# A change to a kernel

A Trainium2 kernel in Tile for eight cores. Each change is traced through the code before it is run; then its result is given, and at the end why.

## The reference

~~~python
import numpy as np
import jax
import jax.numpy as jnp
def _softmax(x, axis=-1):
    return jax.nn.softmax(x, axis=axis)
def _gelu(x):
    return jax.nn.gelu(x, approximate=True)
def _silu(x):
    return jax.nn.silu(x)
def _sigmoid(x):
    return jax.nn.sigmoid(x)
def _layernorm(x, axis=-1, eps=1e-5):
    m = jnp.mean(x, axis=axis, keepdims=True)
    v = jnp.var(x, axis=axis, keepdims=True)
    return (x - m) / jnp.sqrt(v + eps)
def _scatter_add(tgt, idx, src, axis=0):
    return tgt.at[idx].add(src)
def _segment_sum(src, seg, n):
    return jax.ops.segment_sum(src, seg, n)
kernel_name = 'mk_conv_preact_d1_conv_nhwc64_9be2af'
def setup_float32(seed: int = 0):
    np.random.seed(seed)
    _w = jnp.asarray
    def _rec_inputs():
        import jax
        import jax.numpy as jnp
        _gk = jax.random.key(0)
        x = -0.0001246 + 0.9999 * jax.random.normal(jax.random.fold_in(_gk, 1), (8192, 9, 9, 64), jnp.float32)
        return x
    x = _rec_inputs()
    def _L0_conv_setup():
        import jax, jax.numpy as jnp
        import numpy as np
        WS, STRIDE, GRID, HW = (3, 2, 4, 9)
        HEADS, HEAD_DIM, DIM = (4, 16, 64)
        INNER = HEADS * HEAD_DIM
        BATCH = 8192
        _RI = (np.arange(GRID) * STRIDE)[:, None] + np.arange(WS)[None, :]
        _coords = np.array([[x, y] for x in range(WS) for y in range(WS)])
        _REL = _coords[None, :, :] - _coords[:, None, :] + (WS - 1)
        key = jax.random.key(0)
        ks = jax.random.split(key, 6)
        return {'x': jax.random.normal(ks[0], (BATCH, HW, HW, DIM), jnp.float32), 'w_qkv': jax.random.normal(ks[1], (3 * INNER, DIM), jnp.float32) * 0.05, 'pos_embedding': jax.random.normal(ks[2], (2 * WS - 1, 2 * WS - 1), jnp.float32), 'w1': jax.random.normal(ks[3], (DIM // 2, INNER), jnp.float32) * 0.05, 'b1': jnp.zeros((DIM // 2,), jnp.float32), 'ln_g': jnp.ones((DIM // 2,), jnp.float32), 'ln_b': jnp.zeros((DIM // 2,), jnp.float32), 'w2': jax.random.normal(ks[4], (DIM, DIM // 2), jnp.float32) * 0.05, 'b2': jnp.zeros((DIM,), jnp.float32)}
    _L0_conv_all = _L0_conv_setup()
    _L0_conv_in = {k: v for k, v in _L0_conv_all.items() if k in ('w_qkv', 'pos_embedding', 'w1', 'b1', 'ln_g', 'ln_b', 'w2', 'b2', )}
    del _L0_conv_all
    return {
        "x": x,
        "L0_conv_w_qkv": _L0_conv_in["w_qkv"],
        "L0_conv_pos_embedding": _L0_conv_in["pos_embedding"],
        "L0_conv_w1": _L0_conv_in["w1"],
        "L0_conv_b1": _L0_conv_in["b1"],
        "L0_conv_ln_g": _L0_conv_in["ln_g"],
        "L0_conv_ln_b": _L0_conv_in["ln_b"],
        "L0_conv_w2": _L0_conv_in["w2"],
        "L0_conv_b2": _L0_conv_in["b2"],
    }
def reference_float32(x, L0_conv_w_qkv, L0_conv_pos_embedding, L0_conv_w1, L0_conv_b1, L0_conv_ln_g, L0_conv_ln_b, L0_conv_w2, L0_conv_b2):
    import jax
    import jax.numpy as jnp
    def _L0_conv_ref(x, w_qkv, pos_embedding, w1, b1, ln_g, ln_b, w2, b2):
        import jax, jax.numpy as jnp
        import numpy as np
        WS, STRIDE, GRID, HW = (3, 2, 4, 9)
        HEADS, HEAD_DIM, DIM = (4, 16, 64)
        INNER = HEADS * HEAD_DIM
        BATCH = 8192
        _RI = (np.arange(GRID) * STRIDE)[:, None] + np.arange(WS)[None, :]
        _coords = np.array([[x, y] for x in range(WS) for y in range(WS)])
        _REL = _coords[None, :, :] - _coords[:, None, :] + (WS - 1)
        b = x.shape[0]
        ri = jnp.asarray(_RI)
        rel0 = jnp.asarray(_REL[..., 0])
        rel1 = jnp.asarray(_REL[..., 1])
        qkv = jnp.einsum('bhwc,oc->bhwo', x, w_qkv)
        win = qkv[:, ri[:, None, :, None], ri[None, :, None, :], :]
        win = win.reshape(b, GRID * GRID, WS * WS, 3 * INNER)
        q, k, v = jnp.split(win, 3, axis=-1)
        def to_heads(t):
            return t.reshape(b, GRID * GRID, WS * WS, HEADS, HEAD_DIM).transpose(0, 3, 1, 2, 4)
        q, k, v = (to_heads(q), to_heads(k), to_heads(v))
        bias = pos_embedding[rel0, rel1]
        attn = jnp.einsum('bhwid,bhwjd->bhwij', q, k) * HEAD_DIM ** (-0.5) + bias
        attn = jax.nn.softmax(attn, axis=-1)
        out = jnp.einsum('bhwij,bhwjd->bhwid', attn, v)
        outf = out.transpose(0, 3, 1, 4, 2).reshape(b, WS * WS * INNER, GRID * GRID)
        tmp = outf.reshape(b, INNER, WS, WS, GRID, GRID).transpose(0, 4, 5, 2, 3, 1)
        canvas = jnp.zeros((b, HW, HW, INNER), out.dtype)
        canvas = canvas.at[:, ri[:, None, :, None], ri[None, :, None, :], :].add(tmp)
        h1 = jnp.einsum('bhwc,oc->bhwo', canvas, w1) + b1
        mu = jnp.mean(h1, -1, keepdims=True)
        var = jnp.var(h1, -1, keepdims=True)
        h1 = (h1 - mu) * jax.lax.rsqrt(var + 1e-05) * ln_g + ln_b
        h1 = jax.nn.gelu(h1, approximate=False)
        return jnp.einsum('bhwc,oc->bhwo', h1, w2) + b2
    def _gn(v, G=32, eps=1e-5):
        B_, H_, W_, C_ = v.shape
        g = v.reshape(B_, H_, W_, G, C_ // G)
        m = jnp.mean(g, axis=(1, 2, 4), keepdims=True)
        s = jnp.var(g, axis=(1, 2, 4), keepdims=True)
        return ((g - m) / jnp.sqrt(s + eps)).reshape(v.shape)
    def _ln_c(v, eps=1e-6):
        m = jnp.mean(v, axis=-1, keepdims=True)
        s = jnp.var(v, axis=-1, keepdims=True)
        return (v - m) / jnp.sqrt(s + eps)
    def _ln_t(v, eps=1e-5):
        m = jnp.mean(v, axis=-1, keepdims=True)
        s = jnp.var(v, axis=-1, keepdims=True)
        return (v - m) / jnp.sqrt(s + eps)
    def _to_tokens(v):
        B_, H_, W_, C_ = v.shape
        return v.reshape(B_, H_ * W_, C_)
    def _from_tokens(t, like):
        return t.reshape(like.shape)
    x = x + _L0_conv_ref(_gn(x), L0_conv_w_qkv, L0_conv_pos_embedding, L0_conv_w1, L0_conv_b1, L0_conv_ln_g, L0_conv_ln_b, L0_conv_w2, L0_conv_b2)
    return x
_drawn_inputs = setup_float32
def setup_float32(seed=0):
    import zlib
    import numpy as np
    out = dict(_drawn_inputs(seed))
    spreads = {'L0_conv_b1': (0.0, 0.1),
     'L0_conv_ln_g': (1.0, 0.2),
     'L0_conv_ln_b': (0.0, 0.442),
     'L0_conv_b2': (0.0, 0.1)}
    factors = {}
    for name, (base, spread) in spreads.items():
        noise = np.random.default_rng([zlib.crc32(name.encode()), seed]).standard_normal(out[name].shape)
        drawn = base * np.exp(spread * noise) if base else spread * noise
        out[name] = jnp.asarray(drawn.astype(out[name].dtype))
    for name, factor in factors.items():
        out[name] = (out[name] * factor).astype(out[name].dtype)
    return out
def setup_inputs():
    return {k: jnp.asarray(v).astype(jnp.bfloat16) for k, v in setup_float32(0).items()}
def reference(**inputs):
    out = reference_float32(**{k: v.astype(jnp.float32) for k, v in inputs.items()})
    return jax.tree.map(lambda v: v.astype(jnp.bfloat16), out)
~~~

## The kernel

This version passes the check below. Lines that stand in the diff are not repeated here, as marked.

~~~python
import numpy as np
import concourse.bass as bass
from concourse import mybir
from concourse.libnrt import PhysicalAddress
from concourse.replica_groups import get_dma_mask_from_physical, logical_to_physical_core_id
BF = mybir.dt.bfloat16
F32 = mybir.dt.float32
ACT = mybir.ActivationFunctionType
ALU = mybir.AluOpType
AX = mybir.AxisListType
NCORE = 8
T = 128
NT = 8
BLK = 32
SAFE_LO = 2.0 ** -40
SAFE_HI = 2.0 ** 60
BIAS_MAX = 40.0
def input_shard_spec():
    return {}
def _consts():
    c = {}
    c["ident"] = np.eye(128, dtype=np.float32)
    p = np.arange(128)
    sec, ch = p // 64, p % 64
    same = (ch[:, None] // 2 == ch[None, :] // 2).astype(np.float32)
    c["gsum0"] = same * (sec[:, None] == 0)
    c["gsum1"] = same
    blk = (p[:, None] // 32 == p[None, :] // 32).astype(np.float32)
    c["mean32"] = blk / 32.0
    c["cent32"] = np.eye(128, dtype=np.float32) - blk / 32.0
    z = np.zeros((108, 16, 64), np.float32)
    for m in range(16):
        for h in range(4):
            z[27 * h:27 * h + 27, m, 16 * h + m] = 1.0
    c["zden"] = z.reshape(108, 1024)
    oh = np.zeros((25, 36, 27), np.float32)
    mk = np.zeros((27, 36), np.float32)
    for gx in range(4):
        for r in range(3):
            for s in range(3):
                col = gx * 9 + r * 3 + s
                for rj in range(3):
                    for sj in range(3):
                        j = rj * 9 + 2 * gx + sj
                        oh[(rj - r + 2) * 5 + (sj - s + 2), col, j] = 1.0
                        mk[j, col] = 1.0
    c["oneh"] = oh.reshape(25, 972)
    c["wmask"] = mk
    w = np.zeros((128, 9, 2, 2, 2, 2), np.float32)
    for q in range(128):
        hd = q % 64
        for i in range(9):
            rs = (64 * i + hd) % 9
            r, s = rs // 3, rs % 3
            for dr in range(2):
                for ds in range(2):
                    yp, xp = r - 2 * dr, s - 2 * ds
                    if yp in (0, 1) and xp in (0, 1) and not (dr == 0 and r == 2) and not (ds == 0 and s == 2):
                        w[q, i, dr, ds, yp, xp] = 1.0
    c["w1mask"] = w.reshape(128, 144)
    return c
class K:
    pass
def _setup(tc, nc, ins, k, pool, spool, pp, dpool):
    cn = _consts()
    def const(name):
        a = cn[name]
        d = nc.inline_tensor(a, name="cst_" + name)
        t = pool.tile(list(a.shape), BF, name="c_" + name)
        nc.gpsimd.dma_start(out=t[:], in_=d[:, :])
        return t
    k.ident = const("ident")
    k.gsum0 = const("gsum0")
    k.gsum1 = const("gsum1")
    k.mean32 = const("mean32")
    cent = const("cent32")
    k.zden = const("zden")
    oneh = const("oneh")
    wmask = const("wmask")
    w1mask = const("w1mask")
    wq, w1, w2 = ins["L0_conv_w_qkv"], ins["L0_conv_w1"], ins["L0_conv_w2"]
    wqs = pool.tile([64, 3, 64], BF, name="wqs")
# ... lines 83 to 89 stand in the diff
        nc.vector.memset(wb[:], 0.0)
        nc.vector.tensor_copy(out=wb[0:64, 0:64], in_=pt[0:64, 0, 0:64])
        nc.vector.tensor_copy(out=wb[64:128, 64:128], in_=pt[64:128, 0, 0:64])
# ... lines 93 to 99 stand in the diff
    dr = dpool.tile([576, 32], BF, name="w1rep")
    nc.sync.dma_start(out=dr[:, :].rearrange("(c r) o -> c r o", r=9), in_=w1r[:])
    gt = pool.tile([128, 9, 32], BF, name="w1gat")
    for hf in range(2):
        nc.sync.dma_start(out=gt[64 * hf:64 * hf + 64], in_=dr[:, :].rearrange("(i p) o -> p i o", p=64))
    k.w4 = pool.tile([128, 9, 16, 32], BF, name="w4")
    for i in range(9):
        nc.vector.tensor_tensor(
            out=k.w4[:, i], in0=gt[:, i:i + 1, :].to_broadcast([128, 16, 32]),
            in1=w1mask[:, 16 * i:16 * i + 16, None].to_broadcast([128, 16, 32]), op=ALU.mult)
    w2s = pool.tile([64, 32], BF, name="w2s")
# ... lines 111 to 117 stand in the diff
        nc.vector.tensor_copy(out=k.w2bd[32 * cl:32 * cl + 32, 64 * cl:64 * cl + 64], in_=pt2[32 * cl:32 * cl + 32, 0, 0:64])
    vb = pool.tile([128, 3], BF, name="vb")
# ... lines 120 to 126 stand in the diff
    nc.vector.tensor_copy(out=k.vec[:, 1:3], in_=vb[:, 1:3])
    nc.vector.memset(k.vec[:, 3:4], 1e-5)
    k.b1c, k.lng, k.lnb, k.eps = (k.vec[:, j:j + 1] for j in range(4))
    k.b2 = pool.tile([128, 64], BF, name="b2")
# ... lines 131 to 137 stand in the diff
    k.biasv = pool.tile([27, 36], F32, name="biasv")
    nc.vector.tensor_copy(out=k.biasv[:], in_=pe[0:27, 0, 0:36])
    ef = pool.tile([27, 36], F32, name="ef")
    nc.scalar.activation(out=ef[:], in_=k.biasv[:], func=ACT.Exp)
    k.expb = pool.tile([108, 36], BF, name="expb")
    eb = pool.tile([27, 36], BF, name="eb")
    nc.vector.tensor_tensor(out=eb[:], in0=ef[:], in1=wmask[:], op=ALU.mult)
    for h in range(4):
        nc.sync.dma_start(out=k.expb[27 * h:27 * h + 27], in_=eb[:])
    k.safe = pool.tile([128, 144], F32, name="safe")
    nc.gpsimd.memset(k.safe[:], 1.0)
    k.kbd = []
    k.vbd = []
    k.xt = []
    for j in range(2):
        kb = pool.tile([128, 216 * 32 + 640], BF, name=f"kbd{j}")
        nc.gpsimd.memset(kb[:].bitcast(mybir.dt.uint32), 0)
        k.kbd.append(kb)
        vb_ = pool.tile([108, 2, 2, 4, 2, 64, 4], BF, name=f"vbd{j}")
        nc.vector.memset(vb_[:].rearrange("p a b c d e f -> p (a b c d e f)").bitcast(mybir.dt.uint32), 0)
        k.vbd.append(vb_)
        x_ = pool.tile([128, 64, T], BF, name=f"xt{j}")
        nc.gpsimd.memset(x_[:, 45:64].rearrange("p a b -> p (a b)").bitcast(mybir.dt.uint32), 0)
# ... lines 161 to 262 stand in the diff
                for gyy in range(2):
# ... lines 264 to 412 stand in the diff
    phys = logical_to_physical_core_id(arm.logical - rank, arm.node_id_4)
    pa = PhysicalAddress.from_phys(phys, node_id=arm.node_id_4)
    return rank, pa, get_dma_mask_from_physical(arm.pa.phys, phys)
def _mask_of(arm, rank):
    src = logical_to_physical_core_id(arm.logical - arm.logical % NCORE + rank, arm.node_id_4)
    dst = logical_to_physical_core_id(arm.logical - arm.logical % NCORE, arm.node_id_4)
    return get_dma_mask_from_physical(src, dst)
def _exchange(tc, nc, cc, j, obuf, recv, outf, last):
    for arm in tc.SwitchCoreId([mybir.EngineType.Pool]):
        rank, pa, mask = _chip_root(arm)
        if rank:
            if True:
                a, e = CHUNKS[j]
                cc.remote_dma(recv[j][rank - 1], obuf[j][:], remote_sem=cc.sems[j], pid=pa.pnc,
                              routing_id=pa.rid, dma_engine_mask=mask)
        else:
            if j == 0:
                cc.wait_entry_barrier(synchronizes=[recv[0][:]])
            for c in ([j - 1] if j else []) + ([j] if last else []):
                a, e = CHUNKS[c]
                inc = sum(bin(_mask_of(arm, r)).count("1") for r in range(1, NCORE))
                cc.wait_inc(cc.sems[c], inc, acquire=[recv[c][:]])
                for r in range(1, NCORE):
                    nc.gpsimd.dma_start(out=outf[r * NT * T + a * T:r * NT * T + e * T, :], in_=recv[c][r - 1])
def kernel(tc, ins, outs):
    from contextlib import ExitStack
    nc = tc.nc
    pid = nc.sync.partition_id()
    k = K()
    with ExitStack() as es, nc.allow_low_precision(reason="bf16 storage"):
        _pools(tc, es, k)
        x2 = ins["x"][:, :, :, :].rearrange("b h w c -> b (h w c)")
        outf = outs[0][:, :, :, :].rearrange("b h w c -> b (h w c)")
        pdr = es.enter_context(tc.tile_pool(name="pdr", bufs=1, space=bass.MemoryType.DRAM))
# ... lines 447 to 453 stand in the diff
            j = [c for c, (a, e) in enumerate(CHUNKS) if a <= t < e][0]
            a, e = CHUNKS[j]
            nc.sync.dma_start(out=outf[t * T:t * T + T, :], in_=xt[:])
# ... lines 457 to 470 stand in the diff
~~~

## The check

Each version is built for the chip and then run in the instruction-level simulator with its race detector on. The run must end, and the outputs must be finite and agree with the reference within bounds. A version can fail by a data race, a semaphore race, a deadlock, NaN or inf, wrong values, a read of memory that it has not written, or a refusal by the build. The simulator fills memory that was never written with NaN and refuses most reads of bytes that still belong to an earlier tile. Tile gives a tile its slot at its first write; tiles of one tag take their slots in the order in which the code first writes them, while other ready work may be reordered; a deadlock over slots is found when the kernel is built.

## Change 1, to the kernel above

~~~diff
--- before.py
+++ after.py
@@ -83,7 +83,7 @@
     nc.sync.dma_start(out=wqs[:], in_=wq[:, :].rearrange("(t o) c -> o t c", t=3))
     k.wbd = []
     for t in range(3):
-        pt = pp.tile([128, 2, 1024], BF, name="ptw", tag="g")
+        pt = pp.tile([128, 2, 1024], BF, name="ptw", tag="h")
         nc.tensor.transpose(pt[0:64, 0, 0:64], wqs[:, t, :], k.ident[0:64, 0:64])
         nc.tensor.transpose(pt[64:128, 0, 0:64], wqs[:, t, :], k.ident[0:64, 0:64])
         wb = pool.tile([128, 128], BF, name=f"wbd{t}")
@@ -93,7 +93,7 @@
         k.wbd.append(wb)
     w1s = pool.tile([32, 64], BF, name="w1s")
     nc.sync.dma_start(out=w1s[:], in_=w1[:, :])
-    pw = pp.tile([128, 2, 512], F32, name="pw1", tag="g")
+    pw = pp.tile([128, 2, 512], F32, name="pw1", tag="h")
     nc.tensor.matmul(pw[0:64, 0, 0:32], lhsT=w1s[:], rhs=cent[0:32, 0:32], start=True, stop=True)
     w1r = pool.tile([64, 9, 32], BF, name="w1r")
     nc.vector.tensor_copy(out=w1r[:], in_=pw[0:64, 0:1, 0:32].to_broadcast([64, 9, 32]))
@@ -111,7 +111,7 @@
     nc.sync.dma_start(out=w2s[:], in_=w2[:, :])
     k.w2bd = pool.tile([128, 256], BF, name="w2bd")
     nc.vector.memset(k.w2bd[:], 0.0)
-    pt2 = pp.tile([128, 2, 1024], BF, name="ptw2", tag="g")
+    pt2 = pp.tile([128, 2, 1024], BF, name="ptw2", tag="h")
     for cl in range(4):
         nc.tensor.transpose(pt2[32 * cl:32 * cl + 32, 0, 0:64], w2s[:], k.ident[0:64, 0:64])
     for cl in range(4):
@@ -120,7 +120,7 @@
     for j, nm in enumerate(("L0_conv_b1", "L0_conv_ln_g", "L0_conv_ln_b")):
         for cl in range(4):
             nc.scalar.dma_start(out=vb[32 * cl:32 * cl + 32, j:j + 1], in_=ins[nm][:].unsqueeze(1))
-    pb = pp.tile([128, 2, 512], F32, name="pb", tag="g")
+    pb = pp.tile([128, 2, 512], F32, name="pb", tag="h")
     nc.tensor.matmul(pb[:, 0, 0:1], lhsT=cent[:], rhs=vb[:, 0:1], start=True, stop=True)
     k.vec = pool.tile([128, 4], F32, name="vec")
     nc.vector.tensor_copy(out=k.vec[:, 0:1], in_=pb[:, 0, 0:1])
@@ -131,7 +131,7 @@
     nc.sync.dma_start(out=k.b2[:], in_=ins["L0_conv_b2"][:].unsqueeze(0).to_broadcast([128, 64]))
     pos = pool.tile([25, 1], BF, name="pos")
     nc.sync.dma_start(out=pos[:], in_=ins["L0_conv_pos_embedding"][:, :].rearrange("a b -> (a b)").unsqueeze(1))
-    pe = pp.tile([128, 2, 512], F32, name="pe", tag="g")
+    pe = pp.tile([128, 2, 512], F32, name="pe", tag="h")
     for col in range(36):
         nc.tensor.matmul(pe[0:27, 0, col:col + 1], lhsT=oneh[:, 27 * col:27 * col + 27],
                          rhs=pos[:], start=True, stop=True)
@@ -161,102 +161,140 @@
         k.xt.append(x_)
     nc.scalar.preload_act_table_set("natural_log_exp_and_others")
     k.blkno = 0
-def _front(nc, k, t, xsrc):
-    st = K()
-    st.x = k.px.tile([T, 5184], BF, name="x")
-    nc.sync.dma_start(out=st.x[:], in_=xsrc)
-    xt = k.xt[t % 2]
-    st.xn = xt
-    xv = st.x[:].rearrange("p (a c) -> p a c", c=64)
-    for c0 in range(0, 45, 16):
-        n = min(16, 45 - c0)
-        pt = k.pg.tile([128, 2, 1024], BF, name="pt", tag="g")
+class _Tile:
+    def __init__(self, tc, nc, k, t, xsrc):
+        self.tc, self.nc, self.k, self.t, self.xsrc = tc, nc, k, t, xsrc
+        self.xt = k.xt[t % 2]
+    def load(self):
+        self.x = self.k.px.tile([T, 5184], BF, name="x", tag="x")
+        self.nc.sync.dma_start(out=self.x[:], in_=self.xsrc)
+    def transpose(self, u):
+        nc, k = self.nc, self.k
+        c0 = 8 * u
+        n = min(8, 45 - c0)
+        xv = self.x[:].rearrange("p (a c) -> p a c", c=64)
+        pt = k.pg.tile([128, 1024], BF, name="pt", tag="g")
         for j in range(n):
-            q = c0 + j
             for s in range(2):
-                nc.tensor.transpose(pt[64 * s:64 * s + 64, j // 8, (j % 8) * 128:(j % 8) * 128 + 128], xv[:, q + 36 * s, :], k.ident[:])
-        nc.vector.tensor_copy(out=xt[:, c0:c0 + n, :], in_=pt[:].rearrange("p a b -> p (a b)")[:, 0:n * 128].rearrange("p (a b) -> p a b", b=128))
-    yield st
-    ps = k.pg.tile([128, 2, 512], F32, name="pstat", tag="g")
-    for q in range(45):
-        nc.tensor.matmul(ps[:, 0, 0:T], lhsT=(k.gsum0 if q < 9 else k.gsum1)[:], rhs=xt[:, q, :], start=(q == 0), stop=(q == 44))
-    m = k.psm.tile([128, T], BF, name="m")
-    nc.scalar.activation(out=m[:], in_=ps[:, 0, 0:T], func=ACT.Copy, scale=1.0 / 162.0)
-    for c0 in range(0, 45, 9):
-        nc.vector.tensor_tensor(out=xt[:, c0:c0 + 9], in0=xt[:, c0:c0 + 9], in1=m[:, None, :].to_broadcast([128, 9, T]), op=ALU.subtract)
-        sq = k.psm.tile([128, 9, T], BF, name="sq")
-        nc.gpsimd.tensor_tensor(out=sq[:], in0=xt[:, c0:c0 + 9], in1=xt[:, c0:c0 + 9], op=ALU.mult)
-        for j in range(9):
-            q = c0 + j
-            nc.tensor.matmul(ps[:, 1, 0:T], lhsT=(k.gsum0 if q < 9 else k.gsum1)[:], rhs=sq[:, j, :], start=(q == 0), stop=(q == 44))
-    yield st
-    lv = k.psm.tile([128, T], F32, name="lv")
-    nc.scalar.activation(out=lv[:], in_=ps[:, 1, 0:T], func=ACT.Ln, scale=1.0 / 162.0, bias=k.eps)
-    rs = k.psm.tile([128, T], BF, name="rs")
-    nc.scalar.activation(out=rs[:], in_=lv[:], func=ACT.Exp, scale=-0.5)
-    for c0 in range(0, 45, 15):
-        nc.vector.tensor_tensor(out=xt[:, c0:c0 + 15], in0=xt[:, c0:c0 + 15], in1=rs[:, None, :].to_broadcast([128, 15, T]), op=ALU.mult)
-    nc.gpsimd.tensor_tensor(out=xv, in0=xv, in1=k.b2[:, None, :].to_broadcast([128, 81, 64]), op=ALU.add)
-    st.g = k.pgl.tile([128, T, 25], BF, name="g")
-    yield st
-def _qk(nc, k, st, b):
-    bk = K()
-    bk.q = k.pq.tile([128, 45, 32], BF, name="q")
-    kk = k.pk.tile([128, 45, 32], BF, name="k")
-    bk.kbd = k.kbd[k.blkno % 2]
-    bk.vbd = k.vbd[k.blkno % 2]
-    k.blkno += 1
-    xb = st.xn[:, 0:45].rearrange("p q (m b n) -> p q m b n", m=2, b=4)[:, :, :, b]
-    def mm(pt, bank, which, c0):
-        nc.tensor.matmul(pt[:, bank, 0:480].rearrange("p (q m n) -> p q m n", m=2, n=16), lhsT=k.wbd[which][:],
-                         rhs=xb[:, c0:c0 + 15], start=True, stop=True)
-    pq = k.pg.tile([128, 2, 512], F32, name="pq", tag="g")
-    mm(pq, 0, 0, 0)
-    mm(pq, 1, 0, 15)
-    nc.scalar.activation(out=bk.q[:, 0:30].rearrange("p (a q) i -> p a (q i)", a=2), in_=pq[:, :, 0:480], func=ACT.Copy)
-    pk = k.pg.tile([128, 2, 512], F32, name="pk", tag="g")
-    mm(pk, 0, 1, 0)
-    mm(pk, 1, 1, 15)
-    nc.vector.tensor_copy(out=kk[:, 0:30].rearrange("p (a q) i -> p a (q i)", a=2), in_=pk[:, :, 0:480])
-    pr = k.pg.tile([128, 2, 512], F32, name="pr", tag="g")
-    mm(pr, 0, 1, 30)
-    mm(pr, 1, 0, 30)
-    nc.vector.tensor_copy(out=kk[:, 30:45].rearrange("p q i -> p (q i)"), in_=pr[:, 0, 0:480])
-    nc.scalar.activation(out=bk.q[:, 30:45].rearrange("p q i -> p (q i)"), in_=pr[:, 1, 0:480], func=ACT.Copy)
-    kd = bk.kbd[:, 0:216 * 32].rearrange("p (g h f) -> p g h f", g=2, h=4)
-    kf = kk[:].rearrange("p q i -> p (q i)")
-    for h in range(4):
-        for s in range(2):
-            p0 = 64 * s + 16 * h
-            src = kf[p0:p0 + 16, 0:864]
-            src = bass.AP(tensor=src.tensor, offset=src.offset, ap=[list(src.ap[0]), [576, 2], [1, 864]])
-            nc.sync.dma_start(out=kd[p0:p0 + 16, :, h], in_=src)
-    return bk
-def _v(nc, k, st, bk, b):
-    vs = k.pv.tile([90, 4, 2, 64, 4], BF, name="vs")
-    xp = st.xn[:].rearrange("p q (m i) -> p (q m) i", m=2)
-    for n0 in range(0, 16, 8):
-        pt = k.pg.tile([128, 2, 512], F32, name="pv", tag="g")
-        for n in range(8):
-            nc.tensor.matmul(pt[:, n // 4].rearrange("p (s c f) -> p s c f", s=2, c=4)[:, :, n % 4],
-                             lhsT=xp[:, :, 16 * b + n0 + n], rhs=k.wbd[2][:], start=True, stop=True)
-        a0 = n0 // 4
-        nc.vector.tensor_copy(
-            out=vs[:, a0:a0 + 2].rearrange("p a s f c -> p (a s) c f"),
-            in_=pt[0:90].rearrange("p a (s c f) -> p (a s) c f", s=2, c=4))
-    for gyy in range(2):
+                nc.tensor.transpose(pt[64 * s:64 * s + 64, j * 128:j * 128 + 128], xv[:, c0 + j + 36 * s, :], k.ident[:])
+        nc.vector.tensor_copy(out=self.xt[:, c0:c0 + n, :], in_=pt[:, 0:n * 128].rearrange("p (a b) -> p a b", b=128))
+    def _stat(self, src):
+        nc, k = self.nc, self.k
+        ps = k.ph.tile([128, 2, 512], F32, name="pstat", tag="h")
+        for q in range(45):
+            nc.tensor.matmul(ps[:, 0, 0:T], lhsT=(k.gsum0 if q < 9 else k.gsum1)[:], rhs=src(q), start=(q == 0), stop=(q == 44))
+        return ps
+    def mean(self):
+        ps = self._stat(lambda q: self.xt[:, q, :])
+        self.m = self.k.psm.tile([128, T], BF, name="m")
+        self.nc.scalar.activation(out=self.m[:], in_=ps[:, 0, 0:T], func=ACT.Copy, scale=1.0 / 162.0)
+    def centre(self, u):
+        nc, k = self.nc, self.k
+        c0 = 9 * u
+        xs = self.xt[:, c0:c0 + 9]
+        nc.vector.tensor_tensor(out=xs, in0=xs, in1=self.m[:, None, :].to_broadcast([128, 9, T]), op=ALU.subtract)
+        if u < 4:
+            dst = self.x[:, 1152 * u:1152 * u + 1152].rearrange("p (q i) -> p q i", i=T)
+        else:
+            self.sq = k.psq.tile([128, 9, T], BF, name="sq")
+            dst = self.sq[:]
+        nc.gpsimd.tensor_tensor(out=dst, in0=xs, in1=xs, op=ALU.mult)
+    def var(self):
+        nc, k = self.nc, self.k
+        ps = self._stat(lambda q: self.x[:, 128 * q:128 * q + 128] if q < 36 else self.sq[:, q - 36])
+        lv = k.psm.tile([128, T], F32, name="lv")
+        nc.scalar.activation(out=lv[:], in_=ps[:, 0, 0:T], func=ACT.Ln, scale=1.0 / 162.0, bias=k.eps)
+        self.rs = k.psm.tile([128, T], BF, name="rs")
+        nc.scalar.activation(out=self.rs[:], in_=lv[:], func=ACT.Exp, scale=-0.5)
+    def norm(self, u):
+        xs = self.xt[:, 15 * u:15 * u + 15]
+        self.nc.vector.tensor_tensor(out=xs, in0=xs, in1=self.rs[:, None, :].to_broadcast([128, 15, T]), op=ALU.mult)
+    def reload(self):
+        self.r = self.k.px.tile([T, 5184], BF, name="xr", tag="x")
+        self.nc.sync.dma_start(out=self.r[:], in_=self.xsrc)
+    def bias2(self, u):
+        xv = self.r[:].rearrange("p (a c) -> p a c", c=64)[:, 27 * u:27 * u + 27]
+        self.nc.gpsimd.tensor_tensor(out=xv, in0=xv, in1=self.k.b2[:, None, :].to_broadcast([128, 27, 64]), op=ALU.add)
+    def gelu(self):
+        nc, k = self.nc, self.k
+        gf = self.g[:].rearrange("p a b -> p (a b)")
+        nc.scalar.activation(out=gf, in_=gf, func=ACT.Gelu, scale=k.lng, bias=k.lnb)
+        nc.scalar.preload_act_table_set("natural_log_exp_and_others")
+    def out(self, u):
+        nc, k = self.nc, self.k
+        xv = self.r[:].rearrange("p (y x c) -> p y x c", x=9, c=64)
+        pt = k.pg.tile([128, 512], F32, name="pw2", tag="g")
+        if u < 10:
+            ey, e0 = u // 2, 2 * (u % 2)
+            for j in range(2):
+                nc.tensor.matmul(pt[:, 256 * j:256 * j + 256], lhsT=self.g[:, :, 5 * ey + e0 + j], rhs=k.w2bd[:], start=True, stop=True)
+            ny = 2 if ey < 4 else 1
+            dst = xv[:, 2 * ey:2 * ey + ny, 2 * e0:2 * e0 + 4].rearrange("p y (a b) c -> p y a (b c)", b=2)
+            src = pt[:].rearrange("p (a y f) -> p y a f", a=2, y=2)[:, 0:ny]
+            nc.vector.tensor_tensor(out=dst, in0=src, in1=dst, op=ALU.add)
+        else:
+            w2 = k.w2bd[:].rearrange("p (y x c) -> p y x c", y=2, x=2)[:, :, 0, :]
+            if u == 10:
+                for ey in range(4):
+                    nc.tensor.matmul(pt[:, 128 * ey:128 * ey + 128].rearrange("p (a b) -> p a b", b=64),
+                                     lhsT=self.g[:, :, 5 * ey + 4], rhs=w2, start=True, stop=True)
+                dst, src = xv[:, 0:8, 8, :], pt[:].rearrange("p (a b) -> p a b", b=64)
+            else:
+                nc.tensor.matmul(pt[:, 0:64], lhsT=self.g[:, :, 24], rhs=w2[:, 0], start=True, stop=True)
+                dst, src = xv[:, 8, 8, :], pt[:, 0:64]
+            nc.vector.tensor_tensor(out=dst, in0=src, in1=dst, op=ALU.add)
+SG = (3, 3, 3, 3, 2, 2)
+class _Block:
+    def __init__(self, nc, k, tl, B):
+        self.nc, self.k, self.tl, self.b = nc, k, tl, B % 4
+        self.kbd, self.vbd = k.kbd[B % 2], k.vbd[B % 2]
+    def qk(self, u):
+        nc, k = self.nc, self.k
+        c0 = 15 * (u // 2)
+        if u == 0:
+            self.q = k.pq.tile([128, 45, 32], BF, name="q")
+            self.kk = k.pk.tile([128, 45, 32], BF, name="k")
+        xb = self.tl.xt[:, c0:c0 + 15].rearrange("p q (m b n) -> p q m b n", m=2, b=4)[:, :, :, self.b]
+        which = 1 - u % 2
+        pt = k.pg.tile([128, 512], F32, name="pqk", tag="g")
+        nc.tensor.matmul(pt[:, 0:480].rearrange("p (q m n) -> p q m n", m=2, n=16), lhsT=k.wbd[which][:], rhs=xb, start=True, stop=True)
+        if which:
+            nc.vector.tensor_copy(out=self.kk[:, c0:c0 + 15].rearrange("p q i -> p (q i)"), in_=pt[:, 0:480])
+        else:
+            nc.scalar.activation(out=self.q[:, c0:c0 + 15].rearrange("p q i -> p (q i)"), in_=pt[:, 0:480], func=ACT.Copy)
+    def kdiag(self):
+        kd = self.kbd[:, 0:216 * 32].rearrange("p (g h f) -> p g h f", g=2, h=4)
+        kf = self.kk[:].rearrange("p q i -> p (q i)")
         for h in range(4):
-            for im in range(2):
-                s0 = 36 * gyy + im
-                nc.sync.dma_start(
-                    out=bk.vbd[27 * h:27 * h + 27, im, gyy].rearrange("p a s f c -> p (a s) (f c)")[:, :, 64 * h:64 * h + 64],
-                    in_=vs[s0:s0 + 53:2].rearrange("p a s f c -> p (a s) (f c)")[:, :, 64 * h:64 * h + 64])
-def _scores(nc, k, bk, b):
-    kbd = bk.kbd
-    bk.p = k.pp_.tile([108, 16, 2, 144], BF, name="p")
-    qv = bk.q[:].rearrange("p (y x) i -> p y x i", x=9)
-    for n0 in range(0, 16, 3):
-        nn = min(3, 16 - n0)
+            for s in range(2):
+                p0 = 64 * s + 16 * h
+                src = kf[p0:p0 + 16, 0:864]
+                src = bass.AP(tensor=src.tensor, offset=src.offset, ap=[list(src.ap[0]), [576, 2], [1, 864]])
+                self.nc.sync.dma_start(out=kd[p0:p0 + 16, :, h], in_=src)
+    def v(self, u):
+        nc, k = self.nc, self.k
+        if u == 0:
+            self.vs = k.pv.tile([90, 4, 2, 64, 4], BF, name="vs")
+        xp = self.tl.xt[:].rearrange("p q (m i) -> p (q m) i", m=2)
+        pt = k.pg.tile([128, 512], F32, name="pv", tag="g")
+        pv = pt[:].rearrange("p (s c f) -> p s c f", s=2, c=4)
+        for c in range(4):
+            nc.tensor.matmul(pv[:, :, c], lhsT=xp[:, :, 16 * self.b + 4 * u + c], rhs=k.wbd[2][:], start=True, stop=True)
+        nc.scalar.activation(out=self.vs[:, u].rearrange("p s f c -> p s c f"), in_=pv[0:90], func=ACT.Copy)
+    def vdiag(self):
+        for gyy in range(2):
+            for h in range(4):
+                for im in range(2):
+                    s0 = 36 * gyy + im
+                    self.nc.sync.dma_start(
+                        out=self.vbd[27 * h:27 * h + 27, im, gyy].rearrange("p a s f c -> p (a s) (f c)")[:, :, 64 * h:64 * h + 64],
+                        in_=self.vs[s0:s0 + 53:2].rearrange("p a s f c -> p (a s) (f c)")[:, :, 64 * h:64 * h + 64])
+    def score(self, u):
+        nc, k = self.nc, self.k
+        if u == 0:
+            self.p = k.pp_.tile([108, 16, 2, 144], BF, name="p")
+        n0, nn = sum(SG[:u]), SG[u]
+        qv = self.q[:].rearrange("p (y x) i -> p y x i", x=9)
         sp = k.ps.tile([128, 2, 512], F32, name="s", tag="s")
         for n in range(nn):
             for im in range(2):
@@ -264,149 +302,192 @@
                     for s in range(2):
                         img = 16 * im + n0 + n
                         co = ((n * 2 + im) * 2 + gyy) * 36
-                        y0 = 2 * gyy
-                        base = qv[64 * s:64 * s + 64, y0:y0 + 3, :, img]
+                        base = qv[64 * s:64 * s + 64, 2 * gyy:2 * gyy + 3, :, img]
                         ap = [list(z) for z in base.ap]
                         rows, cols = ap[1], ap[2]
                         mvap = bass.AP(tensor=base.tensor, offset=base.offset,
                                        ap=[ap[0], [cols[0] * 2, 4], [rows[0], 3], [cols[0], 3]])
                         k0 = gyy * 108 * 32 + img
-                        nc.tensor.matmul(sp[:, s, co:co + 36], lhsT=kbd[64 * s:64 * s + 64, k0:k0 + 127 * 32 + 1:32],
+                        nc.tensor.matmul(sp[:, s, co:co + 36], lhsT=self.kbd[64 * s:64 * s + 64, k0:k0 + 127 * 32 + 1:32],
                                          rhs=mvap, start=True, stop=True)
-        pv = bk.p[:, n0:n0 + nn].rearrange("p n m (s f) -> p s (n m) f", s=2)
+        pv = self.p[:, n0:n0 + nn].rearrange("p n m (s f) -> p s (n m) f", s=2)
         nc.scalar.activation(out=pv, in_=sp[0:108, :, 0:nn * 144].rearrange("p s (a f) -> p s a f", f=72), func=ACT.Exp, scale=0.25)
-        fl = bk.p[:, n0:n0 + nn].rearrange("p n m (u f) -> p (n m u) f", f=36)
+        fl = self.p[:, n0:n0 + nn].rearrange("p n m (u f) -> p (n m u) f", f=36)
         nc.vector.tensor_tensor(out=fl, in0=fl, in1=k.expb[:, None, :].to_broadcast([108, nn * 8, 36]), op=ALU.mult)
-    pd = k.pg.tile([128, 2, 512], F32, name="pden", tag="g")
-    for n in range(16):
-        for im in range(2):
-            nc.tensor.matmul(pd[64 * im:64 * im + 64, 0, 0:144], lhsT=k.zden[:, 64 * n:64 * n + 64], rhs=bk.p[:, n, im, :],
-                             start=(n == 0), stop=(n == 15))
-    den = k.psm.tile([128, 144], F32, name="den")
-    nc.scalar.activation(out=den[:], in_=pd[:, 0, 0:144], func=ACT.Ln)
-    rec = k.psm.tile([128, 144], BF, name="rec")
-    nc.scalar.activation(out=rec[:], in_=den[:], func=ACT.Exp, scale=-1.0)
-    sd = k.pd.tile([8, 16 * 144], BF, name="recd")
-    nc.sync.dma_start(out=sd[:].rearrange("c (n f) -> (c n) f", f=144), in_=rec[:])
-    bk.rb = k.prb.tile([128, 16, 144], BF, name="rb")
-    nc.sync.dma_start(out=bk.rb[:].rearrange("p n f -> p (n f)"), in_=sd[:].unsqueeze(1).to_broadcast([8, 16, 2304]))
-def _mix(nc, k, st, bk, b):
-    o = k.po.tile([128, 16, 144], BF, name="o")
-    for n0 in range(0, 16, 6):
-        nn = min(6, 16 - n0)
-        pn = k.pg.tile([128, 2, 512], F32, name="pn", tag="g")
-        for n in range(nn):
+    def den(self):
+        nc, k = self.nc, self.k
+        pd = k.pg.tile([128, 512], F32, name="pden", tag="g")
+        for n in range(16):
+            for im in range(2):
+                nc.tensor.matmul(pd[64 * im:64 * im + 64, 0:144], lhsT=k.zden[:, 64 * n:64 * n + 64], rhs=self.p[:, n, im, :],
+                                 start=(n == 0), stop=(n == 15))
+        lden = k.psm.tile([128, 144], F32, name="lden")
+        nc.scalar.activation(out=lden[:], in_=pd[:, 0:144], func=ACT.Ln)
+        rec = k.psm.tile([128, 144], BF, name="rec")
+        nc.scalar.activation(out=rec[:], in_=lden[:], func=ACT.Exp, scale=-1.0)
+        self.sd = k.pd.tile([8, 16 * 144], BF, name="recd")
+        nc.sync.dma_start(out=self.sd[:].rearrange("c (n f) -> (c n) f", f=144), in_=rec[:])
+    def spread(self):
+        k = self.k
+        self.rb = k.prb.tile([128, 16, 144], BF, name="rb")
+        self.nc.sync.dma_start(out=self.rb[:].rearrange("p n f -> p (n f)"), in_=self.sd[:].unsqueeze(1).to_broadcast([8, 16, 2304]))
+    def av(self, u):
+        nc, k = self.nc, self.k
+        if u == 0:
+            self.o = k.po.tile([128, 16, 144], BF, name="o")
+        n0, nn = sum(SG[:u]), SG[u]
+        pn = k.pg.tile([128, 512], F32, name="pn", tag="g")
+        for n in range(n0, n0 + nn):
             for gy in range(4):
                 for im in range(2):
-                    co = (n % 3) * 144 + gy * 36
-                    nc.tensor.matmul(pn[64 * im:64 * im + 64, n // 3, co:co + 36],
-                                     lhsT=bk.vbd[:, im, gy % 2, (n0 + n) // 4, gy // 2, :, (n0 + n) % 4],
-                                     rhs=bk.p[:, n0 + n, im, 36 * gy:36 * gy + 36], start=True, stop=True)
-        if nn == 6:
-            nc.vector.tensor_tensor(out=o[:, n0:n0 + 6].rearrange("p (a n) f -> p a (n f)", a=2), in0=pn[:, :, 0:432],
-                                    in1=bk.rb[:, n0:n0 + 6].rearrange("p (a n) f -> p a (n f)", a=2), op=ALU.mult)
-        else:
-            for a in range((nn + 2) // 3):
-                w = min(3, nn - 3 * a)
-                nc.vector.tensor_tensor(out=o[:, n0 + 3 * a:n0 + 3 * a + w].rearrange("p n f -> p (n f)"), in0=pn[:, a, 0:144 * w],
-                                        in1=bk.rb[:, n0 + 3 * a:n0 + 3 * a + w].rearrange("p n f -> p (n f)"), op=ALU.mult)
-    ov = o[:].rearrange("p n (y x i) -> p n y x i", y=4, x=4)
-    hp = k.pg.tile([128, 2, 512], F32, name="hp", tag="g")
-    for i in range(9):
-        for dr in range(2):
-            for ds in range(2):
-                for im in range(2):
-                    hv = hp[:, im, 0:400].rearrange("p (n y x) -> p n y x", y=5, x=5)
-                    nc.tensor.matmul(hv[:, :, dr:dr + 4, ds:ds + 4],
-                                     lhsT=k.w4[64 * im:64 * im + 64, i, 8 * dr + 4 * ds:8 * dr + 4 * ds + 4, :],
-                                     rhs=ov[64 * im:64 * im + 64, :, :, :, i],
-                                     start=(i == 0 and dr == 0 and ds == 0), stop=(i == 8 and dr == 1 and ds == 1),
-                                     skip_group_check=True)
-    hs = k.pln.tile([128, 2, 400], BF, name="hs")
-    nc.scalar.activation(out=hs[:], in_=hp[:, :, 0:400], func=ACT.Square, bias=k.b1c)
-    hc = k.pln.tile([128, 2, 400], BF, name="hc")
-    nc.vector.tensor_scalar(out=hc[:], in0=hp[:, :, 0:400], scalar1=k.b1c, scalar2=None, op0=ALU.add)
-    pv = k.pg.tile([128, 2, 512], F32, name="pvar", tag="g")
-    for im in range(2):
-        nc.tensor.matmul(pv[:, im, 0:400], lhsT=k.mean32[:], rhs=hs[:, im], start=True, stop=True)
-    nc.scalar.activation(out=pv[:, :, 0:400], in_=pv[:, :, 0:400], func=ACT.Ln, bias=k.eps)
-    rs = k.pln.tile([128, 2, 400], BF, name="hrs")
-    nc.scalar.activation(out=rs[:], in_=pv[:, :, 0:400], func=ACT.Exp, scale=-0.5)
-    gv = st.g[:].rearrange("p (m b n) e -> p m b (n e)", m=2, b=4)[:, :, b]
-    nc.gpsimd.tensor_tensor(out=gv, in0=hc[:], in1=rs[:], op=ALU.mult)
-def _tail(tc, nc, k, st):
-    gf = st.g[:].rearrange("p a b -> p (a b)")
-    ge = nc.scalar.activation(out=gf, in_=gf, func=ACT.Gelu, scale=k.lng, bias=k.lnb)
-    with tc.issue_after(ge.ins if hasattr(ge, "ins") else ge):
-        nc.scalar.preload_act_table_set("natural_log_exp_and_others")
-    xv = st.x[:].rearrange("p (y x c) -> p y x c", x=9, c=64)
-    for ey in range(5):
-        pt = k.pg.tile([128, 2, 512], F32, name="pw2", tag="g")
-        pf = pt[:].rearrange("p a b -> p (a b)")
-        for ex in range(4):
-            nc.tensor.matmul(pf[:, 256 * ex:256 * ex + 256], lhsT=st.g[:, :, 5 * ey + ex], rhs=k.w2bd[:], start=True, stop=True)
-        pe = pf.rearrange("p (x y f) -> p x y f", y=2, f=128)
-        for yp in range(2):
-            y = 2 * ey + yp
-            if y > 8:
-                continue
-            dst = xv[:, y, 0:8].rearrange("p (a b) c -> p a (b c)", b=2)
-            nc.vector.tensor_tensor(out=dst, in0=pe[:, :, yp], in1=dst, op=ALU.add)
-    pt = k.pg.tile([128, 2, 512], F32, name="pw2", tag="g")
-    for ey in range(5):
-        nc.tensor.matmul(pt[:].rearrange("p a b -> p (a b)")[:, 128 * ey:128 * ey + (128 if ey < 4 else 64)].rearrange("p (a b) -> p a b", b=64),
-                         lhsT=st.g[:, :, 5 * ey + 4], rhs=k.w2bd[:].rearrange("p (y x c) -> p y x c", y=2, x=2)[:, 0:(2 if ey < 4 else 1), 0, :], start=True, stop=True)
-    nd = pt[:].rearrange("p a b -> p (a b)")
-    dst = xv[:, 0:8, 8, :]
-    nc.vector.tensor_tensor(out=dst, in0=nd[:, 0:512].rearrange("p (a b) -> p a b", b=64), in1=dst, op=ALU.add)
-    nc.vector.tensor_tensor(out=xv[:, 8, 8, :], in0=nd[:, 512:576], in1=xv[:, 8, 8, :], op=ALU.add)
+                    co = (n - n0) * 144 + gy * 36
+                    nc.tensor.matmul(pn[64 * im:64 * im + 64, co:co + 36],
+                                     lhsT=self.vbd[:, im, gy % 2, n // 4, gy // 2, :, n % 4],
+                                     rhs=self.p[:, n, im, 36 * gy:36 * gy + 36], start=True, stop=True)
+        nc.vector.tensor_tensor(out=self.o[:, n0:n0 + nn].rearrange("p n f -> p (n f)"), in0=pn[:, 0:144 * nn],
+                                in1=self.rb[:, n0:n0 + nn].rearrange("p n f -> p (n f)"), op=ALU.mult)
+    def fold(self, i0, i1):
+        nc, k = self.nc, self.k
+        if i0 == 0:
+            self.hp = k.ph.tile([128, 2, 512], F32, name="hp", tag="h")
+        ov = self.o[:].rearrange("p n (y x i) -> p n y x i", y=4, x=4)
+        for i in range(i0, i1):
+            for dr in range(2):
+                for ds in range(2):
+                    w = 128 if i == 0 or dr == 0 else (64 if ds == 0 else 32)
+                    for im in range(2):
+                        hv = self.hp[0:w, im, 0:400].rearrange("p (n y x) -> p n y x", y=5, x=5)
+                        c = 8 * dr + 4 * ds
+                        nc.tensor.matmul(hv[:, :, dr:dr + 4, ds:ds + 4],
+                                         lhsT=k.w4[64 * im:64 * im + 64, i, c:c + w // 32, :],
+                                         rhs=ov[64 * im:64 * im + 64, :, :, :, i],
+                                         start=(i == 0 and dr == 0 and ds == 0), stop=(i == 8 and dr == 1 and ds == 1),
+                                         skip_group_check=True)
+    def square(self):
+        nc, k = self.nc, self.k
+        self.hs = k.pln.tile([128, 2, 400], BF, name="hs")
+        nc.scalar.activation(out=self.hs[:], in_=self.hp[:, :, 0:400], func=ACT.Square, bias=k.b1c)
+        self.hc = k.pln.tile([128, 2, 400], BF, name="hc")
+        nc.vector.tensor_scalar(out=self.hc[:], in0=self.hp[:, :, 0:400], scalar1=k.b1c, scalar2=None, op0=ALU.add)
+    def norm(self):
+        nc, k = self.nc, self.k
+        for im in range(2):
+            nc.tensor.matmul(self.hp[:, im, 0:400], lhsT=k.mean32[:], rhs=self.hs[:, im], start=True, stop=True)
+        nc.scalar.activation(out=self.hp[:, :, 0:400], in_=self.hp[:, :, 0:400], func=ACT.Ln, bias=k.eps)
+        rs = k.pln.tile([128, 2, 400], BF, name="hrs")
+        nc.scalar.activation(out=rs[:], in_=self.hp[:, :, 0:400], func=ACT.Exp, scale=-0.5)
+        if self.b == 0:
+            self.tl.g = k.pgl.tile([128, T, 25], BF, name="g")
+        gv = self.tl.g[:].rearrange("p (m b n) e -> p m b (n e)", m=2, b=4)[:, :, self.b]
+        nc.gpsimd.tensor_tensor(out=gv, in0=self.hc[:], in1=rs[:], op=ALU.mult)
 def _pools(tc, es, k):
     def sb(name, bufs):
         return es.enter_context(tc.sbuf_pool(name=name, bufs=bufs))
     k.pc = sb("pc", 1)
     k.px = sb("px", 2)
-    k.pxt = None
     k.pq = sb("pq", 2)
-    k.pk = sb("pk", 2)
+    k.pk = sb("pk", 1)
     k.pv = sb("pv", 1)
     k.pp_ = sb("pp", 2)
-    k.prb = sb("prb", 2)
+    k.prb = sb("prb", 1)
     k.po = sb("po", 1)
     k.pgl = sb("pgl", 1)
     k.pln = sb("pln", 1)
+    k.psq = sb("psq", 1)
     k.psm = sb("psm", 2)
     k.ps = es.enter_context(tc.psum_pool(name="ps", bufs=2))
+    k.ph = es.enter_context(tc.psum_pool(name="ph", bufs=1))
     k.pg = es.enter_context(tc.psum_pool(name="pg", bufs=2))
-    k.pd = es.enter_context(tc.tile_pool(name="pd", bufs=4, space=bass.MemoryType.DRAM))
+    k.pd = es.enter_context(tc.tile_pool(name="pd", bufs=2, space=bass.MemoryType.DRAM))
 def main_loop(tc, nc, k, xsrc, emit, nt):
-    sts = {}
-    def front(t):
-        for s in _front(nc, k, t, xsrc(t)):
-            sts[t] = s
-            yield
-    for _ in front(0):
-        pass
+    tl = [_Tile(tc, nc, k, t, xsrc(t)) for t in range(nt)]
     nb = 4 * nt
-    bks = {0: _qk(nc, k, sts[0], 0)}
-    fr = iter(())
-    for B in range(nb + 1):
+    bl = [_Block(nc, k, tl[B // 4], B) for B in range(nb)]
+    f = tl[0]
+    f.load()
+    for u in range(6):
+        f.transpose(u)
+    f.mean()
+    for u in range(5):
+        f.centre(u)
+    f.var()
+    for u in range(3):
+        f.norm(u)
+    for u in range(6):
+        bl[0].qk(u)
+    bl[0].kdiag()
+    def step(B):
         t, b = divmod(B, 4)
-        if B < nb:
-            _v(nc, k, sts[t], bks[B], b)
-            if B + 1 < nb:
-                bks[B + 1] = _qk(nc, k, sts[(B + 1) // 4], (B + 1) % 4)
-            _scores(nc, k, bks[B], b)
-        if B:
-            tp, bp = divmod(B - 1, 4)
-            _mix(nc, k, sts[tp], bks[B - 1], bp)
-            if bp == 3:
-                _tail(tc, nc, k, sts[tp])
-                emit(tp, sts[tp].x)
-        if B < nb:
-            if b == 0 and t + 1 < nt:
-                fr = front(t + 1)
-            if b < 3:
-                next(fr, None)
+        cur = bl[B] if B < nb else None
+        nxt = bl[B + 1] if B + 1 < nb else None
+        prv = bl[B - 1] if 0 <= B - 1 < nb else None
+        old = bl[B - 2] if 0 <= B - 2 < nb else None
+        front = tl[t + 1] if t + 1 < nt else None
+        back = tl[t - 1] if t else None
+        for s in range(6):
+            if cur:
+                cur.score(s)
+            if s == 0 and b == 0:
+                if front:
+                    if t == 0:
+                        front.load()
+                    front.transpose(0)
+                if back:
+                    back.reload()
+            if s < 2 and nxt:
+                for u in range(3):
+                    nxt.qk(3 * s + u)
+                if s == 1:
+                    nxt.kdiag()
+            if s == 1 and prv:
+                prv.den()
+            if s in (1, 2) and old:
+                old.fold(5 * (s - 1), 5 + 4 * (s - 1))
+                if s == 2:
+                    old.square()
+            if s in (2, 3) and cur:
+                cur.v(2 * (s - 2))
+                cur.v(2 * (s - 2) + 1)
+                if s == 3:
+                    cur.vdiag()
+            if s == 2 and prv:
+                prv.spread()
+            if s == 3 and old:
+                old.norm()
+            if s >= 3 and prv:
+                prv.av(2 * (s - 3))
+                prv.av(2 * (s - 3) + 1)
+            if b == 0:
+                if front:
+                    if s < 5:
+                        front.transpose(s + 1)
+                    else:
+                        front.mean()
+                if back and s >= 3:
+                    back.bias2(s - 3)
+            if b == 1:
+                if front:
+                    if s < 5:
+                        front.centre(s)
+                    else:
+                        front.var()
+                if back and s == 5:
+                    back.gelu()
+            if b == 2:
+                if back and s < 4:
+                    for u in range(3):
+                        back.out(3 * s + u)
+                if back and s == 4:
+                    emit(t - 1, back.r)
+                if front and s in (1, 2, 3):
+                    front.norm(s - 1)
+            if b == 3 and s == 2 and t + 2 < nt:
+                tl[t + 2].load()
+    for B in range(nb + 2):
+        step(B)
+    for u in range(12):
+        tl[nt - 1].out(u)
+    emit(nt - 1, tl[nt - 1].r)
 CHUNKS = ((0, 2), (2, 4), (4, 6), (6, 7), (7, 8))
 def _chip_root(arm):
     rank = arm.logical % NCORE
@@ -447,7 +528,7 @@
         obuf = [pdr.tile([(e - a) * T, 5184], BF, name=f"obuf{j}") for j, (a, e) in enumerate(CHUNKS)]
         recv = [pdr.tile([NCORE - 1, (e - a) * T, 5184], BF, name=f"recv{j}") for j, (a, e) in enumerate(CHUNKS)]
         cc = es.enter_context(tc.collective(replica_groups=[list(range(NCORE))], shared_outs=[r[:] for r in recv], sems=len(CHUNKS)))
-        _setup(tc, nc, ins, k, k.pc, None, k.pg, k.pd)
+        _setup(tc, nc, ins, k, k.pc, None, k.ph, k.pd)
         def xsrc(t):
             return x2[bass.ds(pid * (NT * T) + t * T, T), :]
         def emit(t, xt):
@@ -457,14 +538,16 @@
             nc.sync.dma_start(out=obuf[j][(t - a) * T:(t - a) * T + T, :], in_=xt[:])
             if t == e - 1:
                 _exchange(tc, nc, cc, j, obuf, recv, outf, e == NT)
-        main_loop(tc, nc, k, xsrc, emit, NT)
+        with tc.manual_schedule():
+            main_loop(tc, nc, k, xsrc, emit, NT)
 def bench_kernel(tc, ins, outs):
     from contextlib import ExitStack
     nc = tc.nc
     k = K()
     with ExitStack() as es, nc.allow_low_precision(reason="bf16 storage"):
         _pools(tc, es, k)
-        _setup(tc, nc, ins, k, k.pc, None, k.pg, k.pd)
+        _setup(tc, nc, ins, k, k.pc, None, k.ph, k.pd)
         x2 = ins["x"][:, :, :, :].rearrange("b h w c -> b (h w c)")
         outf = outs[0][:, :, :, :].rearrange("b h w c -> b (h w c)")
-        main_loop(tc, nc, k, lambda t: x2[t * T:t * T + T, :], lambda t, xt: nc.sync.dma_start(out=outf[t * T:t * T + T, :], in_=xt[:]), NT)
+        with tc.manual_schedule():
+            main_loop(tc, nc, k, lambda t: x2[t * T:t * T + T, :], lambda t, xt: nc.sync.dma_start(out=outf[t * T:t * T + T, :], in_=xt[:]), NT)
~~~

### Trace

1. The diff, hunk by hunk.
- `_setup`: five PSUM tiles move from tag `g` to tag `h`; `_setup` is now handed `k.ph`.
- `_front`, `_qk`, `_v`, `_scores`, `_mix` and `_tail` become `_Tile` and `_Block` methods. Tag `g` tiles shrink to one bank; `pstat` and `hp` use `h`; squares go into `x`; a reload `xr` shares tag `x`; `fold` narrows its output to `w` partitions.
- `_pools`: `pk` and `prb` drop to 1 buffer, `psq` and `ph` are added, DRAM `pd` drops to 2.
- `main_loop` interleaves blocks B+1, B, B-1 and B-2 over six sub-steps.
- Both kernels run the loop under `tc.manual_schedule()`.

2. PSUM space. Tag `s` takes 2 x 2 banks, `h` takes 1 x 2, `g` takes 2 x 1: 4 + 2 + 2 = 8, exactly what the Trainium skill's PSUM page gives. `pt [128, 1024]` in bf16 is 2048 bytes, one bank. In SBUF, `pk` frees 2880 bytes, `prb` 4608, and `sq` goes from two buffers of 2304 to one. Space shrinks.

3. Setup on one `h` slot: is an earlier tile read after the next is first written? Each `ptw` is copied into `wb` before the next trip; `pw` goes to `w1r`, `ptw2` to `w2bd`, `pb` to `k.vec`, `pe` to `biasv`. The printed uses are disjoint in time.

4. Does `fold` with `w` of 64 or 32 drop terms? The mask needs `yp = r - 2*dr`, and for dr=1 excludes all but r=2, so yp=0. Thus dr=1, ds=0 has only columns yp=0 (two groups, 64), and dr=1, ds=1 has one (32). For dr=0 all 128 stay. At i=0 every write is 128 wide, so all quadrants get their bits. The `start` at (0,0,0) clears bank `im` over all four quadrants; elements on row or column 4 are overwritten by their first writer, then added to. The two row tiles use different banks. The values hold.

5. `hp` life: fold at s=1 (i 0..4) and s=2 (i 5..8), `square` at s=2, then `norm` at s=3 overwrites it with the variance after both reads, and takes Ln and Exp. Within the steps, `pstat` comes only at s=5 of b=0 and b=1. One `h` buffer suffices.

6. Tag `x`, two slots. x0, x1; x2 at B=3 s=2 follows x0's last use, `var`. At B=4, xr0 follows x1's `var` at B=1. At B=7, x3 follows x2's `var` at B=5. At B=8, xr1 follows xr0's emit at B=6. The last, xr7, loads at B=32. Squares fill 36 x 128 = 4608 of 5184 columns plus nine in `sq`, after the transposes have read `x`; `xr` restores the residual. This order closes.

7. Other buffers. `kk`: written at s=0 and 1, read by `kdiag` at s=1, rewritten next step. `rb`: spread at s=2, read by `av` at s=3 to 5, rewritten next step at s=2. `o`: the old one is folded at s=1 and 2, the new one begins at s=3. `p` has two buffers: B-2's last `av` is at step B-1. `vbd[B % 2]` is rewritten at B s=3, after `av` of B-2 in step B-1. `kbd[(B+1) % 2]` is rewritten at s=1 after the scores of B-1. `xt[(t+1) % 2]` is rewritten from B=4t, after tile t-1's last `v` at B=4t-1. All of these come in the right code order.

8. Operand checks. In `out`, `pt` splits as a=2, y=2, f=128; u of 0 to 9 covers ey 0..4 and x 0..7, u=10 the column x=8 for y 0..7, u=11 the corner. The adds on VectorE have one PSUM input. GpSimd touches only SBUF (`bias2`, squares, `gv`). `v` covers images 16b + 4u + c, u 0..3, and fills `vs[:, u]` before `vdiag`. Statistics, norm and qk of tile t+1 finish before B=4t+3 needs them.

9. Tag `g` in pool `pgl` has bufs=1. The allocating lines are `if self.b == 0: self.tl.g = k.pgl.tile(...)` and then the GpSimd write of `gv`, in `norm`. First trip: B=2, old=bl[0], g0 written at s=3. g0 is filled by blocks 1, 2, 3 at B=3, 4, 5 (s=3); `gelu` follows at B=5 s=5. `out` runs at B=6, where b=2, t=1, back=tl[0]: s=0 issues u 0..2, s=1 u 3..5, s=2 u 6..8, s=3 u 9..11. Also at B=6, old=bl[4], whose b is 0.

10. Which is first at B=6, s=3? The body has `if s == 3 and old: old.norm()` above `if b == 2: if back and s < 4: ... back.out(3 * s + u)`. So g1's first write precedes `out(9)`, `out(10)` and `out(11)`, which still read `self.g[:, :, 22]`, `[:, :, 23]`, the columns 5*ey + 4, and `[:, :, 24]` of g0. g1 can have the single slot only after g0's release, which depends on those matmuls.

11. Could the slot come free anyway? With free reordering, GpSimd would stall while TensorE runs `out(9..11)`; those need `pg` slots and `r`, whose `bias2` finished at B=4, and nothing from g1. No data cycle exists. But the loop now stands in `with tc.manual_schedule():`, which by its name keeps the written order. In that order the `gv` write is placed with its slot held, and the releasing readers stand behind it. The printed code does not show whether the mode holds order only per engine. If the order is global, allocation cannot proceed, and a slot deadlock is reported at build.

12. Does it recur? For every t from 1 to 7 at B=4t+2, up to B=30. The final tile's `out` follows the loop with no newer g. No other pool shows such an inversion.

13. Forecast. Values, PSUM and the remaining tags close. The one inversion is g1's first write ahead of g0's last three readers, with one buffer under a fixed order, first met at B=6, s=3. Overwriting stale bytes or a race is less likely, since the slot release guards it. The expected failure is a slot deadlock found at build; a pass remains possible if other engines may run ahead of the blocked GpSimd write.

Verdict before the run: it deadlocks (chance of passing: 27 in 100).

### Result

The version passed the check.

## Why change 1 passed

A near version gave wrong values:

~~~text
AssertionError: relative error 5.021750e-02 > 2e-2
assert 0.0502175003611056 < 0.02
~~~

From that version to this one:

~~~diff
--- before.py
+++ after.py
@@ -486,5 +486,4 @@
     for B in range(nb + 2):
         step(B)
-    tl[nt - 1].gelu()
     for u in range(12):
         tl[nt - 1].out(u)
~~~

The near version broke the drain after the last tile. The loop runs `for B in range(nb + 2)` with nb = 32, so B reaches 33. There `divmod(33, 4)` gives t = 8, b = 1: `back` is `tl[7]`, `old` is `bl[31]`. `old.norm()` at s = 3 completes tile 7's g; `if back and s == 5: back.gelu()` then applies Gelu, with `k.lng` and `k.lnb`, in place, once. At B = 32 the residual was reloaded and biased, so only `out` and `emit` remain after the loop.

The near version called `tl[nt - 1].gelu()` again after the loop. Its second affine and Gelu over tile 7's g fed `w2bd` finite wrong values, which the message shows: relative error 0.0502 against 2e-2. That rule comes from the code: an in-place activation must run once per tile.

The single-slot `g` also holds: g1's GpSimd write precedes `out(9)` to `out(11)` of g0 in code, but those matmuls need nothing from it. The build's passing shows the slot wait can resolve. Chip behaviour: not run.

The trace in hindsight. Step 11 went wrong. It found that "No data cycle exists", then let the name of `tc.manual_schedule()` stand for one global order in which "allocation cannot proceed". That was assumed, and step 13 made it the forecast. The printed dependencies weigh against it: `gv` is a GpSimd write, while the readers of g0 are TensorE matmuls whose `pg` slots and `r` wait for nothing from g1. The inversion of step 10 is real and recurs up to B = 30 as step 12 counts, yet it only delays GpSimd.

Step 12 looked at the last tile's `out` but not its `gelu`. Running `divmod` for B = 32 and 33 would have shown reload, `bias2`, `norm` and one `gelu` in place, the part that the near version broke. Step 8 misplaces `qk`: for the first block of tile t+1 it runs as `nxt.qk` at s = 0 and 1 of B = 4t+3, so only the statistics and norm finish before that step, and its scores follow at B = 4t+4. The order still holds. The buffer counts of steps 6 and 7 recount correctly.

To carry over. When a loop is re-cut into a software pipeline, run its drain trips by hand and count each in-place operation on the last tile. Before calling a slot inversion across engines a deadlock, check whether the late readers depend on the blocked write or, under a fixed order, on work written after it on its engine.
